# Vision transformer layer: image tokenizer, causal attention and tree-routed feed-forward network

A Trainium2 kernel in raw Bass, and a series of changes to it. Each change is traced through the code, then its result is given.

The kernel tokenizes 16 images of 256 positions, runs 12-head causal attention on each, and then a 21-node tree feed-forward stage over all 32 row tiles. Five engine programs in one block run side by side and meet only at semaphores: the tensor engine transposes and multiplies into eight PSUM banks, ScalarE and the vector engine evacuate them, Pool prepares operands, and DMAs move data. In the closing part the vector engine finishes the tree coefficients `CO` in three row groups and raises `co_ok` once per group. The tensor engine then transposes `CO` in four rounds into the banks named by `CT_BANK`, copies on the vector engine and ScalarE bring them to `CF`, and four rounds of `output` multiply them by `WEX` and add the tokens in `HT`. `own_residual` handles the last image, reading its projection and its logits from `BANK[MA]` and raising `h2_ok` to 16.

## The inputs

The reference program's inputs, by name, type and shape:

~~~text
x: float32 [16, 3, 64, 64]
L0_tok_W0: float32 [64, 48]
L0_tok_b0: float32 [64]
L0_tok_W1: float32 [64, 192]
L0_tok_b1: float32 [64]
L0_tok_W2: float32 [64, 768]
L0_tok_b2: float32 [64]
L0_tok_Wf: float32 [192, 192]
L0_tok_bf: float32 [192]
L0_tok_idx0: int32 [4096]
L0_tok_idx1: int32 [1024]
L0_tok_idx2: int32 [256]
L0_attn_W_attn: float32 [192, 576]
L0_attn_b_attn: float32 [576]
L0_attn_W_proj: float32 [192, 192]
L0_attn_b_proj: float32 [192]
L0_ffn_weights_in: float32 [21, 192]
L0_ffn_weights_out: float32 [21, 192]
~~~

## The kernel

This version passes the check below. Parts that the changes do not touch are left out, as marked.

~~~python
import concourse.bass as bass
from concourse import mybir
from contextlib import ExitStack
B, CH, IMG = 16, 3, 64
GP, EMB = 16, 64
D = 3 * EMB
S = IMG * IMG // GP
P = 128
TT = S // P
NT = B * TT
H, HS = 12, 16
HALF = D // 2
F0, F1, F2 = CH, 4 * CH, 16 * CH
T1, T2 = S // 4, S // 16
NODES = 21
NP = 32
QD = 4
BLOCKS = 2 * D // P
NQ = NT // QD
NA, NB = 4 * QD, 6 * QD
COLS = 22
CHILDREN = 10
EPS = 1e-5
PARTS = 3
KQ = 6 * HS
KM = KQ + 2
G = 3
HG = H // G
SU = 9
VRING, RING = 4, 4
REST = D - P
SQ = 32
SCALE = 0.25
LOWEST = -3.0e38
ROUNDS = (slice(2, 3), slice(0, 2))
TERMS = (((0, 1, 2), (3, 4), (5,)), ((0, 3, 5), (1, 4), (2,)))
def after(engine, semaphore, count):
    if count > 0:
        engine.wait_ge(semaphore, count)
class Image:
    def __init__(self, pair, off):
        self.pair, self.off = pair, off
        number = off if isinstance(pair, int) else None
        self.first, self.second, self.late, self.last = number == 0, number == 1, number == B - 2, number == B - 1
    def __add__(self, n):
        return Image(self.pair, self.off + n)
    def __sub__(self, n):
        return Image(self.pair, self.off - n)
    def count(self, per, more=0):
        return self.pair * (2 * per) + (self.off * per + more)
def vit_tower_kernel(nc, x0, x1, x2, ix0, ix1, ix2, w0, w1t, w2t, wft, bcol, bf,
                     wa, bqk, bvc, wp, bp, wint, wext, wpt, identf, identb, maskv, interp, onesk,
                     out):
    fp32, bf16, i32 = mybir.dt.float32, mybir.dt.bfloat16, mybir.dt.int32
    ALU = mybir.AluOpType
    ACT = mybir.ActivationFunctionType
    AX = mybir.AxisListType
    ctx = ExitStack()
    with ctx:
        def sb(name, shape, dt=fp32):
            return ctx.enter_context(nc.sbuf_tensor(name, shape, dt))
        def sem(name):
            return ctx.enter_context(nc.semaphore(name))
        ID = sb("ID", [P, P])
        CARRY = sb("CARRY", [1, 2])
        WARM = sb("WARM", [1, 3])
        IDB = sb("IDB", [P, P], bf16)
        MASKV = sb("MASKV", [P, S], bf16)
        W0S = sb("W0S", [EMB, GP * F0])
        W1S = sb("W1S", [HALF, 2, EMB])
        W2S = sb("W2S", [2 * F2, GP // 2, EMB])
        WFS = sb("WFS", [P, 3, D])
        WQ = sb("WQ", [P, 2, 2 * P])
        WV = sb("WV", [P, 2, P + D])
        WP = sb("WP", [P, 3, D + NP])
        WPT = sb("WPT", [HALF, 2, 3 * P])
        WEX = sb("WEX", [P, D])
        WIN = sb("WIN", [HALF, 2, NP])
        BC = sb("BC", [P, 3])
        BFB = sb("BFB", [P, D])
        BQK = sb("BQK", [P, BLOCKS])
        BVC = sb("BVC", [P, 2])
        BP = sb("BP", [P, D])
        BPV = sb("BPV", [P, D])
        I0 = sb("I0", [P, TT * GP], i32)
        I1 = sb("I1", [P, GP // 2], i32)
        I2 = sb("I2", [P, 2], i32)
        C0 = sb("C0", [GP * F0, D])
        HT = sb("HT", [P, NT, D])
        ST = sb("ST", [P, NT, 6])
        MV = sb("MV", [P, NT, 2])
        VE = sb("VE", [P, NT])
        SD = sb("SD", [P, NT])
        RSTD = sb("RSTD", [P, NT])
        NMR = sb("NMR", [P, NT])
        XN = sb("XN", [P, TT, D])
        XNT = sb("XNT", [P, 2, S])
        PART = [sb(f"PART{i}", [P, BLOCKS, S], bf16) for i in range(2 * PARTS)]
        RES = sb("RES", [P, BLOCKS, S])
        QS = [sb(f"QS{i}", [KM, H, S], bf16) for i in range(RING - 1)]
        KS = [sb(f"KS{i}", [KM, H, S], bf16) for i in range(RING - 1)]
        VA = [sb(f"VA{i}", [P, TT, H, 32]) for i in range(VRING)]
        MX = sb("MX", [P, TT, H])
        MP = sb("MP", [P, TT, 2, H], bf16)
        MT = sb("MT", [2 * H, S], bf16)
        OB = sb("OB", [P, G, S // SQ, SQ])
        RC = sb("RC", [P, G, S // SQ])
        ON = sb("ON", [P, (S + P) // SQ, SQ])
        ONT = sb("ONT", [P, S + P])
        ST2 = sb("ST2", [P, TT, 6])
        with ExitStack() as early:
            tok = lambda name, shape, dt=fp32: early.enter_context(nc.sbuf_tensor(name, shape, dt))
# ... lines 113 to 120 left out
            LHB = tok("LHB", [P, TT, P])
            LH = tok("LH", [P, NT, P])
            RH = tok("RH", [P, B, D])
        PT = sb("PT", [P, SU, 512])
        QS.append(sb("QSL", [KM, H, S], bf16))
        KS.append(sb("KSL", [KM, H, S], bf16))
        JUNK = sb("JUNK", [P, 6 * 512], bf16)
        WIC = sb("WIC", [HALF, 2, NP])
        X2T = [sb(f"X2T{i}", [HALF, 2, QD * P]) for i in range(2)]
        LGT = [sb(f"LGT{i}", [P, P]) for i in range(2)]
        LG = sb("LG", [P, NT, NP])
        GE = sb("GE", [P, NT, COLS])
        SL = sb("SL", [P, NT, COLS])
        RE = sb("RE", [P, NT, COLS])
        TW = sb("TW", [P, NT, COLS - CHILDREN])
        CO = sb("CO", [P, NT, NP])
        CF = sb("CF", [P, NT // 2 // QD, 2, P])
        BANK = [ctx.enter_context(nc.psum_tensor(f"bank{i}", [P, 512], fp32)) for i in range(8)]
# ... lines 139 to 157 left out
        m_in = sem("m_in")
        rc_ok, on_ok, ont_ok, pj_ps, h2_ok = [
            sem(n) for n in ("rc_ok", "on_ok", "ont_ok", "pj_ps", "h2_ok")]
        lgt_ok, lt_ps, wpf_ps, wpf_ok = [sem(n) for n in ("lgt_ok", "lt_ps", "wpf_ps", "wpf_ok")]
        sum_ps, wic_ok, tree_init, lga_ok, lgd_ok, sl_ok, slc_ok, x2d_ok = [
            sem(n) for n in ("sum_ps", "wic_ok", "tree_init", "lga_ok", "lgd_ok", "sl_ok", "slc_ok", "x2d_ok")]
        gn_ok, pw_ok, ls_ok, tw_ok = sem("gn_ok"), sem("pw_ok"), sem("ls_ok"), sem("tw_ok")
        rw_ok, pool_tree = sem("rw_ok"), sem("pool_tree")
        oa_ok, od_ok = sem("oa_ok"), sem("od_ok")
        st2_ok, mv2_ok = sem("st2_ok"), sem("mv2_ok")
        ld_ones = sem("ld_ones")
        bpv_ps, bpv_ok, hb_ok = sem("bpv_ps"), sem("bpv_ok"), sem("hb_ok")
        x2t_ps, x2t_ok, lg_ps, ge_ok, tree = [
            sem(n) for n in ("x2t_ps", "x2t_ok", "lg_ps", "ge_ok", "tree")]
        co_ok, cot_ps, cfd_ok, cfa_ok, o_ps = [
            sem(n) for n in ("co_ok", "cot_ps", "cfd_ok", "cfa_ok", "o_ps")]
        out_ok = sem("out_ok")
        N_FIRST, N_CONST, N_LATE, N_TREE = 9, 5, 6, 2
        S_BANK = [0, 1]
        T_BANK = [2, 3]
        O_BANK = [4, 5]
        MA, MB = 6, 7
        W_BANK = [O_BANK[0], O_BANK[0], MA]
        OUT_BANK = [0, 1, 2, 3]
        CT_BANK = [O_BANK[1], O_BANK[0], MB, MA]
        ROWS_A, ROWS_B, ROWS_AB, ROWS_C = slice(0, NA), slice(NA, NB), slice(0, NB), slice(NB, NT)
        OWN = slice(NT - TT, NT)
        ROUNDS_OUT = NT // (2 * QD)
        PAIRS = B // 2
        ORDER = ((0, 0), (0, 1), (0, 2), (0, 3), (1, 0), (0, 4), (0, 5), (0, 6), (0, 7)) + tuple((1, q) for q in range(1, PAIRS))
        HEADS, SECOND, OTHERS = slice(0, 2 * TT), slice(2 * TT, 4 * TT), slice(4 * TT, NT)
        def parts(b):
            return PART[PARTS * (b.off % 2):PARTS * (b.off % 2 + 1)]
        def logit_bank(k):
            return BANK[MB if k % 2 else O_BANK[1]]
        def token_bank(i):
            if i < 2 * 4:
                return BANK[(MB, MA)[i % 2]]
            return BANK[{8: 0, 9: 1, 10: MB, 11: O_BANK[1], 12: 0, 13: 1, 14: MA, 15: 1}[i]]
        def copied(i):
            return (x2d_ok, i - 9) if 10 <= i < 14 else (x2t_ok, i + 1 if i < 10 else i - 3)
        block = ctx.enter_context(nc.Block())
        @block.sync
        def _(sp):
            for t, src in ((I2, ix2), (I1, ix1), (I0, ix0)):
                sp.dma_start(t[:, :], src).then_inc(ld_idx, 16)
# ... lines 204 to 226 left out
            def stack(f, w, n):
                sp.wait_ge((p0_ok, p1_ok, p2_ok)[n], f.count(2, 2))
                dst = (QS, KS)[w][f.off % RING]
                for k in TERMS[w][n]:
                    sp.dma_start(dst[HS * k:HS * (k + 1), :, :].rearrange("r h s -> r (h s)"),
                                 parts(f)[n][EMB * w:EMB * (w + 1), :, :].rearrange("p m s -> p (m s)")).then_inc(stacked[w][f.off % 2], 16)
            def maxima(b):
                sp.wait_ge(mt_ok, b.count(1, 1))
                sp.dma_start(QS[b.off % RING][KQ:KM, :, :], MT[:, :]).then_inc(m_in, 16)
# ... lines 236 to 251 left out
            for k in range(ROUNDS_OUT - 1):
                sp.wait_ge(od_ok, 2 * (k + 1))
                sp.wait_ge(oa_ok, 2 * (k + 1))
                sp.dma_start(out[2 * QD * k * P:2 * QD * (k + 1) * P, :].rearrange("(t p) d -> p t d", p=P),
                             HT[:, 2 * QD * k:2 * QD * (k + 1), :]).then_inc(out_ok, 16)
            last_rows = out[NB * P:, :].rearrange("(h j p) d -> j p h d", p=P, h=2)
            for n in range(2):
                for j, done in ((n, od_ok), (2 + n, oa_ok)):
                    sp.wait_ge(done, 2 * (ROUNDS_OUT - 1) + n + 1)
                    sp.dma_start(last_rows[j], HT[:, NB + j:NT:QD, :]).then_inc(out_ok, 16)
            sp.wait_ge(out_ok, 16 * (ROUNDS_OUT - 1 + QD))
        @block.gpsimd
        def _(pool):
            pool.memset(CARRY[:, :], 0.0).then_inc(carry_init, 1)
            pool.memset(WARM[:, :], 1.0).then_inc(carry_init, 1)
            pool.wait_ge(carry_init, 2)
            pool.wait_ge(ld_idx, 48)
# ... lines 269 to 277 left out
            def low(b, w):
                pool.wait_ge(p1_ok, b.count(2, w + 1))
                pool.tensor_tensor(parts(b)[2][:, ROUNDS[w], :], RES[:, ROUNDS[w], :], parts(b)[1][:, ROUNDS[w], :], ALU.subtract).then_inc(p2_ok, 1)
            def biased(b):
                pool.wait_ge(xn_ok, b.count(1, 1))
                if b.first:
                    pool.wait_ge(bpv_ok, 1)
                hv = HT[:, TT * b.off:TT * (b.off + 1), :]
                pool.tensor_tensor(hv, hv, BPV[:, :].rearrange("p (a d) -> p a d", a=1).broadcast_to([P, TT, D]), ALU.add).then_inc(hb_ok, 1)
# ... lines 287 to 297 left out
            def max_parts(b):
                pool.wait_ge(max_ok, b.count(SU, SU))
                if not b.first:
                    pool.wait_ge(mt_ps, b.off)
                pool.tensor_copy(MP[:, :, 0, :], MX[:, :, :]).then_inc(mh_ok, 1)
                pool.wait_ge(mh_ok, b.count(1, 1))
                pool.tensor_tensor(MP[:, :, 1, :], MX[:, :, :], MP[:, :, 0, :], ALU.subtract).then_inc(mp_ok, 1)
# ... lines 305 to 335 left out
            for n in range(B):
                step(Image(0, n))
            pool.memset(CO[:, :, :], 0.0).then_inc(tree_init, 1)
            for g in range(G):
                causal(Image(0, B - 1), g, 0)
                causal(Image(0, B - 1), g, 1)
            steps = [0]
            def link(ins):
                steps[0] += 1
                ins.then_inc(pool_tree, 1)
                pool.wait_ge(pool_tree, steps[0])
            def scaled(rows):
                n = rows.stop - rows.start
                pool.tensor_tensor(SL[:, rows, :], LG[:, rows, 0:COLS],
                                   RSTD[:, rows].rearrange("p (t a) -> p t a", a=1).broadcast_to([P, n, COLS]), ALU.mult).then_inc(sl_ok, 1)
# ... lines 351 to 383 left out
        def _(act):
            act.dma_start(ID[:, :], identf).then_inc(ld_first, 16)
            for h in range(2):
                act.dma_start(W2S[h * F2:(h + 1) * F2, :, :],
# ... lines 388 to 397 left out
            def filters(t):
                nc.scalar.copy(lh[:, :, t, :], LHB[:, t, :].rearrange("k (a n) -> k a n", a=1).broadcast_to([P, B, P])).then_inc(lhb_ok, 1)
            act.wait_ge(ld_interp, 16)
            filters(0)
# ... lines 402 to 409 left out
            act.wait_ge(pe_a, 6)
            nc.scalar.copy(Z2[:, :, :], BANK[1][:, 0:2 * D].rearrange("p (a d) -> p a d", a=2)).then_inc(act_a, 1)
            act.wait_ge(dve_d, 2)
            nc.scalar.copy(RH[0:GP * F0, :, :], C0[:, :].rearrange("p (a d) -> p a d", a=1).broadcast_to([GP * F0, B, D])).then_inc(rhc_ok, 1)
            def patches_t(t, q):
                act.wait_ge(pt_ps, 4 * t + q + 1)
                nc.scalar.copy(lh[0:GP * F0, 4 * q:4 * q + 4, t, :],
                               BANK[q % 2][0:GP * F0, :].rearrange("k (b n) -> k b n", b=4)).then_inc(lh_ok, 1)
# ... lines 418 to 424 left out
            def tokens(t, q):
                n = ORDER.index((t, q))
                act.wait_ge(ht_ps, n + 1)
                nc.scalar.copy(HT[:, :, :].rearrange("p (b t) d -> p b t d", t=TT)[:, 2 * q:2 * q + 2, t, :],
                               BANK[2 + n % 2][:, 0:2 * D].rearrange("p (b d) -> p b d", b=2)).then_inc(ht_ok, 1)
            def deviations(round_, tiles):
                act.wait_ge(var_ok, round_)
                nc.scalar.activation(SD[:, tiles], VE[:, tiles], ACT.Sqrt).then_inc(sd_ok, 1)
            def front(b):
                act.wait_ge(xt_ps, b.count(1, 1))
                nc.scalar.copy(XNT[:, :, :], BANK[O_BANK[1]][:, :].rearrange("p (k s) -> p k s", k=2)).then_inc(xnt_ok, 1)
            def norm(b):
                act.wait_ge(nmr_ok, 2 if b.off < 4 else 3)
                act.wait_ge(xt_ps, b.count(1))
                for t in range(TT):
                    k = TT * b.off + t
                    ins = nc.scalar.activation(XN[:, t, :], HT[:, k, :], ACT.Identity, bias=NMR[:, k:k + 1], scale=RSTD[:, k:k + 1])
                ins.then_inc(xn_ok, 1)
            def values(b):
                act.wait_ge(v_ps, b.count(1, 1))
                if b.first:
                    act.wait_ge(va_init, 2 * VRING)
                if b.off >= VRING:
                    act.wait_ge(av_ps, (b - VRING + 1).count(3))
                nc.scalar.copy(VA[b.off % VRING][:, :, :, 0:HS], BANK[O_BANK[1]][:, 0:2 * D].rearrange("p (t h d) -> p t h d", t=TT, h=H)).then_inc(v_ok, 1)
            def first_part(b, w):
                act.wait_ge((third_ps, q_ps)[w], b.count(1, 1))
                if b.off >= 2 and w == 0:
                    for i in range(2):
                        act.wait_ge(stacked[i][b.off % 2], 6 * 16 * (b.off // 2))
                bank, blocks = (BANK[MB], (0, 1)) if w else (BANK[MA], (2,))
                for n, m in enumerate(blocks):
                    ins = nc.scalar.activation(parts(b)[0][:, m, :], bank[:, n * S:(n + 1) * S], ACT.Identity, bias=BQK[:, m:m + 1])
                ins.then_inc(p0_ok, 1)
            def middle(b, w):
                act.wait_ge(r_ok, b.count(2, w + 1))
                nc.scalar.copy(parts(b)[1][:, ROUNDS[w], :], RES[:, ROUNDS[w], :]).then_inc(p1_ok, 1)
            def exp(b, par, v):
                act.wait_ge(st_ps, b.count(SU, v + 1))
                if not b.first and v % 3 == 0:
                    act.wait_ge(av_ps, (b - 1).count(3, v // 3 + 1))
                nc.scalar.activation(PT[:, v, :], BANK[T_BANK[(SU * par + v) % 2]][:, :], ACT.Exp, scale=SCALE).then_inc(exp_ok, 1)
            def maxima(b):
                act.wait_ge(mt_ps, b.count(1, 1))
                nc.scalar.mul(MT[:, :], BANK[O_BANK[1]][0:2 * H, 0:S // 2].bitcast(bf16), -1.0).then_inc(mt_ok, 1)
            def tokens_t(i):
                act.wait_ge(x2t_ps, B if i == B - 2 else i + 1)
                after(act, lg_ps, i // 2 - 1)
                nc.scalar.copy(X2T[i // 2 % 2][:, :, i % 2 * S:(i % 2 + 1) * S], token_bank(i)[0:HALF, :].rearrange("p (c s) -> p c s", c=2)).then_inc(x2t_ok, 1)
            def logits_t(k):
                act.wait_ge(lg_ps, k + 1)
                after(act, lt_ps, k - 1)
                nc.scalar.copy(LGT[k % 2][:, :], logit_bank(k)[:, 0:P]).then_inc(lgt_ok, 1)
            def logits_back(k):
                act.wait_ge(lt_ps, k + 1)
                nc.scalar.copy(LG[:, QD * k:QD * (k + 1), :], logit_bank(k)[:, P:2 * P].rearrange("p (t n) -> p t n", t=QD)).then_inc(lga_ok, 1)
            def step(b, par):
                f, d = b + 2, b - 1
# ... lines 483 to 568 left out
            tokens(1, 2)
            front(second)
            deviations(2, SECOND)
            tokens(1, 3)
            tokens(1, 4)
            first_part(second, 0)
            first_part(second, 1)
            middle(second, 0)
            middle(second, 1)
            values(second)
            first_step()
            for n in range(1, B - 2):
                step(Image(0, n), n % 2)
            for n in range(B - 2, B):
                closing_step(Image(0, n), n % 2)
            last = Image(0, B - 1)
            def gelu(u, rows):
                act.wait_ge(*((sl_ok, u) if u < 3 else (slc_ok, 1)))
                nc.scalar.activation(GE[:, rows, :], SL[:, rows, :], ACT.Gelu).then_inc(ge_ok, 1)
            def coefficients_t(k):
                act.wait_ge(cot_ps, 2 * (k + 1))
                nc.scalar.copy(CF[:, k, :, :], BANK[CT_BANK[k]][:, 0:2 * P].rearrange("p (h n) -> p h n", h=2)).then_inc(cfa_ok, 1)
            def output(k):
                act.wait_ge(o_ps, k + 1)
                for j in (2, 3):
                    nc.scalar.copy(HT[:, 2 * QD * k + j:2 * QD * (k + 1):QD, :], BANK[OUT_BANK[j]][:, 0:2 * D].rearrange("p (h d) -> p h d", h=2)).then_inc(oa_ok, 1)
            tokens_t(8)
            tokens_t(9)
            for v in range(5):
                exp(last, 1, v)
            logits_t(4)
            for v in range(5, 8):
                exp(last, 1, v)
            logits_t(5)
            exp(last, 1, 8)
            tokens_t(14)
            tokens_t(15)
            logits_t(6)
            deviations(4, ROWS_AB)
            logits_t(7)
            gelu(1, ROWS_A)
            gelu(2, ROWS_B)
            nc.scalar.activation(WARM[:, 0:1], WARM[:, 1:2], ACT.Sqrt)
            deviations(5, ROWS_C)
            nc.scalar.activation(WARM[:, 2:3], WARM[:, 1:2], ACT.Gelu)
            gelu(3, ROWS_C)
            coefficients_t(1)
            output(0)
            coefficients_t(2)
            output(1)
            coefficients_t(3)
            output(2)
            output(3)
        @block.vector
        def _(dve):
            for i in range(VRING):
                nc.vector.memset(VA[i][:, :, :, HS + 1:32], 0.0).then_inc(va_init, 1)
                nc.vector.memset(VA[i][:, :, :, HS:HS + 1], 1.0).then_inc(va_init, 1)
            dve.wait_ge(ld_first, 16 * N_FIRST)
            dve.wait_ge(pe_d, 1)
            nc.vector.tensor_tensor(BFB[:, :], BANK[2][:, 0:D], BFB[:, :], ALU.add).then_inc(dve_d, 1)
            dve.wait_ge(pe_d, 2)
            nc.vector.tensor_copy(C0[:, :], BANK[3][0:GP * F0, 0:D]).then_inc(dve_d, 1)
            for n, q in enumerate((0, 2)):
                dve.wait_ge(pe_d, 3 + n)
                nc.vector.tensor_copy(G1T[:, :, 4 * q:4 * q + 4, :],
                                      BANK[4 + q][0:HALF, :].rearrange("p (b g t) -> p g b t", b=4, g=2)).then_inc(dve_d, 1)
            def sums(q):
                dve.wait_ge(pe_d, 5 + q)
                nc.vector.tensor_tensor(RH[T1:P, 2 * q:2 * q + 2, :], BANK[4 + q % 4][T1:P, 0:2 * D].rearrange("p (b d) -> p b d", b=2),
                                        BFB[T1:P, :].rearrange("p (a d) -> p a d", a=1).broadcast_to([T1, 2, D]), ALU.add).then_inc(dve_d, 1)
            done = [0]
            def statistics(t, q):
                dve.wait_ge(ht_ok, ORDER.index((t, q)) + 1)
                for b in (2 * q, 2 * q + 1):
                    nc.vector.bn_stats(ST[:, TT * b + t, :], HT[:, TT * b + t, :]).then_inc(stat, 1)
                    done[0] += 1
            def variances(tiles):
                nc.vector.tensor_scalar(VE[:, tiles], MV[:, tiles, 1], EPS, None, ALU.add).then_inc(var_ok, 1)
            def aggregate(tiles):
                dve.wait_ge(stat, done[0])
                for k in range(tiles.start, tiles.stop):
                    nc.vector.bn_aggr(MV[:, k, :], ST[:, k, :]).then_inc(stat, 1)
                    done[0] += 1
                dve.wait_ge(stat, done[0])
                variances(tiles)
            def rstd(round_, tiles):
                dve.wait_ge(sd_ok, round_)
                nc.vector.reciprocal(RSTD[:, tiles], SD[:, tiles]).then_inc(rstd_ok, 1)
                dve.wait_ge(rstd_ok, round_)
                nc.vector.scalar_tensor_tensor(NMR[:, tiles], MV[:, tiles, 0], -1.0, RSTD[:, tiles], ALU.mult, ALU.mult).then_inc(nmr_ok, 1)
# ... lines 660 to 682 left out
            def rest(b, w):
# ... lines 684 to 686 left out
                elif not b.first:
                    dve.wait_ge(p2_ok, (b - 1).count(2, w + 1))
                bank, blocks = (BANK[MB], (0, 1)) if w else (BANK[MA], (2,))
                for n, m in enumerate(blocks):
                    ins = nc.vector.scalar_tensor_tensor(RES[:, m, :], bank[:, n * S:(n + 1) * S], BQK[:, m:m + 1], parts(b)[0][:, m, :],
                                                         ALU.add, ALU.subtract)
                ins.then_inc(r_ok, 1)
            def heads_by_token(b, late):
# ... lines 695 to 697 left out
                if late:
                    src, dst = BANK[MA][:, 0:S], OB[:, 2, :, :]
                    nc.vector.transpose(dst.rearrange("p b r -> p (b r)"), src).then_inc(ot_ok, 1)
                else:
                    src, dst = BANK[O_BANK[0]][:, :], OB[:, 0:2, :, :]
                    nc.vector.transpose(dst.rearrange("p g b r -> p (g b r)"), src).then_inc(ot_ok, 1)
            def over_sums(b):
                dve.wait_ge(ot_ok, b.count(2, 2))
                nc.vector.reciprocal(RC[:, :, :], OB[:, :, :, HS]).then_inc(rc_ok, 1)
            def heads_by_row(b):
                dve.wait_ge(on_ok, b.count(2, 2))
                if not b.first:
                    dve.wait_ge(pj_ps, (b - 1).count(1, 1))
                nc.vector.transpose(ONT[:, :], ON[:, :, :].rearrange("p b r -> p (b r)")).then_inc(ont_ok, 1)
            def residual(b):
                dve.wait_ge(pj_ps, b.count(1, 1))
                dve.wait_ge(hb_ok, b.count(1, 1))
                hv = HT[:, TT * b.off:TT * (b.off + 1), :]
                nc.vector.tensor_tensor(hv, BANK[MA][:, 0:2 * D].rearrange("p (t d) -> p t d", t=2), hv, ALU.add).then_inc(h2_ok, 1)
            def residual_statistics(b):
                dve.wait_ge(h2_ok, b.count(1, 1))
                for t in range(TT):
                    nc.vector.bn_stats(ST2[:, t, :], HT[:, TT * b.off + t, :]).then_inc(st2_ok, 1)
                dve.wait_ge(st2_ok, b.count(2, 2))
                for t in range(TT):
                    nc.vector.bn_aggr(MV[:, TT * b.off + t, :], ST2[:, t, :]).then_inc(mv2_ok, 1)
            def centre():
                dve.wait_ge(ld_late, 16 * N_LATE)
                dve.wait_ge(sum_ps, 1)
                nc.vector.scalar_tensor_tensor(WIC[:, :, :], BANK[O_BANK[1]][0:HALF, 0:2 * NP].rearrange("p (c n) -> p c n", c=2), -1.0 / D, WIN[:, :, :],
                                               ALU.mult, ALU.add).then_inc(wic_ok, 1)
            def folded():
                dve.wait_ge(wpf_ps, 1)
                nc.vector.tensor_copy(WP[:, :, D:], BANK[O_BANK[1]][:, 2 * NP:5 * NP].rearrange("p (n k) -> p n k", n=3)).then_inc(wpf_ok, 1)
            def step(b, par):
                f, d = b + 2, b - 1
# ... lines 734 to 796 left out
            def first_low():
                dve.wait_ge(p1_ok, 2)
                dve.wait_ge(p2_ok, 1)
                nc.vector.tensor_tensor(PART[2][:, ROUNDS[1], :], RES[:, ROUNDS[1], :], PART[1][:, ROUNDS[1], :], ALU.subtract).then_inc(p2_ok, 1)
# ... lines 801 to 811 left out
            dve.wait_ge(bpv_ps, 1)
            nc.vector.tensor_tensor(BPV[:, :], BANK[O_BANK[0]][:, 0:D], BP[:, :], ALU.add).then_inc(bpv_ok, 1)
            statistics(0, 4)
            statistics(0, 5)
# ... lines 816 to 836 left out
            def link(ins):
                links[0] += 1
                ins.then_inc(tree, 1)
                dve.wait_ge(tree, links[0])
            def copy_logits(k):
                dve.wait_ge(lt_ps, k + 1)
                nc.vector.tensor_copy(LG[:, QD * k:QD * (k + 1), :], logit_bank(k)[:, P:2 * P].rearrange("p (t n) -> p t n", t=QD)).then_inc(lgd_ok, 1)
            def tokens_t(i):
                dve.wait_ge(x2t_ps, i + 1)
                dve.wait_ge(lg_ps, i // 2 - 1)
                nc.vector.tensor_copy(X2T[i // 2 % 2][:, :, i % 2 * S:(i % 2 + 1) * S], token_bank(i)[0:HALF, :].rearrange("p (c s) -> p c s", c=2)).then_inc(x2d_ok, 1)
            def own_rstd(round_, rows):
                dve.wait_ge(sd_ok, round_)
                nc.vector.reciprocal(RSTD[:, rows], SD[:, rows]).then_inc(rstd_ok, 1)
            def scaled(rows):
                n = rows.stop - rows.start
                nc.vector.tensor_tensor(SL[:, rows, :], LG[:, rows, 0:COLS],
                                        RSTD[:, rows].rearrange("p (t a) -> p t a", a=1).broadcast_to([P, n, COLS]), ALU.mult).then_inc(slc_ok, 1)
# ... lines 855 to 863 left out
            def visits(rows):
                link(nc.vector.reduce_sum(RE[:, rows, 21:22].rearrange("p t a -> p (t a)"), RE[:, rows, 15:20], AX.X))
                nc.vector.tensor_scalar(RE[:, rows, 21:22], RE[:, rows, 21:22], -1.0, 6.0, ALU.mult, ALU.add).then_inc(rw_ok, 1)
            def products(u, rows):
# ... lines 868 to 871 left out
                links[0] += 1
                link(nc.vector.tensor_tensor(CO[:, rows, 1:2 * CHILDREN + 1].rearrange("p t (n c) -> p t n c", c=2),
                                             GE[:, rows, 0:CHILDREN].rearrange("p t (n c) -> p t n c", c=1).broadcast_to([P, m, CHILDREN, 2]),
                                             RE[:, rows, 1:2 * CHILDREN + 1].rearrange("p t (n c) -> p t n c", c=2), ALU.mult))
            def last_node(rows):
                nc.vector.reduce_sum(CO[:, rows, 20:21].rearrange("p t a -> p (t a)"), TW[:, rows, :], AX.X).then_inc(co_ok, 1)
            def own_heads(wide):
                part, cols = (slice(0, 2), slice(0, S)) if wide else (slice(2, 3), slice(S, S + P))
                dve.wait_ge(ot_ok, 2 * B - 1 if wide else 2 * B)
                link(nc.vector.reciprocal(RC[:, part, :], OB[:, part, :, HS]))
                if wide:
                    src, sums = OB[:, 0:2, :, 0:HS], RC[:, 0:2, :].rearrange("p g (b a) -> p g b a", a=1).broadcast_to([P, 2, S // SQ, HS])
                    dst = ON[:, 0:S // SQ, :].rearrange("p b (g d) -> p g b d", g=2)
                else:
                    src, sums = OB[:, 2, :, 0:HS].rearrange("p (t b) d -> p t b d", t=TT), RC[:, 2, :].rearrange("p (t b a) -> p t b a", t=TT, a=1).broadcast_to([P, TT, P // SQ, HS])
                    dst = ON[:, S // SQ:, :].rearrange("p b (t d) -> p t b d", t=TT)
                link(nc.vector.tensor_tensor(dst, src, sums, ALU.mult))
                nc.vector.transpose(ONT[:, cols], ON[:, :, :].rearrange("p b r -> p (b r)")[:, cols]).then_inc(ont_ok, 1)
            def own_residual():
                dve.wait_ge(pj_ps, B)
                dve.wait_ge(hb_ok, B)
                dve.wait_ge(x2t_ps, B)
                rows = BANK[MA][:, 0:2 * (D + NP)].rearrange("p (t d) -> p t d", t=TT)
                nc.vector.tensor_tensor(LG[:, OWN, :], rows[:, :, D:], LG[:, OWN, :], ALU.add).then_inc(ls_ok, 1)
                hv = HT[:, OWN, :]
                nc.vector.tensor_tensor(hv, rows[:, :, 0:D], hv, ALU.add).then_inc(h2_ok, 1)
            def coefficients_t(k):
                dve.wait_ge(cot_ps, 2 * (k + 1))
                nc.vector.tensor_copy(CF[:, k, :, :], BANK[CT_BANK[k]][:, 0:2 * P].rearrange("p (h n) -> p h n", h=2)).then_inc(cfd_ok, 1)
            def output(k):
                dve.wait_ge(o_ps, k + 1)
                for j in (0, 1):
                    h = HT[:, 2 * QD * k + j:2 * QD * (k + 1):QD, :]
                    nc.vector.tensor_tensor(h, BANK[OUT_BANK[j]][:, 0:2 * D].rearrange("p (h d) -> p h d", h=2), h, ALU.add).then_inc(od_ok, 1)
            tokens_t(10)
            tokens_t(11)
            heads_by_row(before)
            tokens_t(12)
            tokens_t(13)
            residual(before)
            residual_statistics(before)
            dve.wait_ge(mv2_ok, 2 * 12)
            variances(ROWS_AB)
            copy_logits(4)
            dve.wait_ge(lga_ok, 4)
            walk(ROWS_A)
            visits(ROWS_A)
            copy_logits(5)
            heads_by_token(last, False)
            own_heads(True)
# ... lines 922 to 949 left out
        def _(pe):
            def second_t(q):
                for j in range(4):
                    ins = nc.tensor.transpose(BANK[q][0:2 * F2, j * P:(j + 1) * P], G2[:, :, 4 * q + j], ID[:, :])
                ins.then_inc(pe_a, 1)
            def first_t(q):
                for j in range(4):
                    ins = nc.tensor.transpose(BANK[4 + q][0:HALF, j * P:(j + 1) * P], G1[:, :, 4 * q + j], ID[:, :])
                ins.then_inc((pe_d, pe_a)[q % 2], 1)
            def patches_t(t, q):
# ... lines 960 to 966 left out
                for j in range(4):
                    ins = nc.tensor.transpose(BANK[q % 2][0:GP * F0, j * P:(j + 1) * P], G0[:, t, :, 4 * q + j], ID[:, :])
                ins.then_inc(pt_ps, 1)
            def sums(q):
# ... lines 971 to 1022 left out
            def xn_t(b):
# ... lines 1024 to 1026 left out
                else:
                    pe.wait_ge(v_ok, b.off)
                bank = BANK[O_BANK[1]]
                for k in range(2):
                    for t in range(TT):
                        ins = nc.tensor.transpose(bank[:, k * S + t * P:k * S + (t + 1) * P], XN[:, t, k * REST:k * REST + P], ID[:, :])
                ins.then_inc(xt_ps, 1)
            def queries_wide(b):
                pe.wait_ge(xnt_ok, b.count(1, 1))
                if not b.first:
                    pe.wait_ge(r_ok, b.count(2))
                for m in range(2):
                    nc.tensor.matmul(BANK[MB][:, m * S:(m + 1) * S], WQ[:, 0, m * P:(m + 1) * P],
                                     XNT[:, 0, :], start=m == 0, stop=False, skip_group_check=True)
            def values_wide(b):
                pe.wait_ge(xnt_ok, b.count(1, 1))
                after(pe, mt_ok, b.off - 2)
                for t in range(TT):
                    nc.tensor.matmul(BANK[O_BANK[1]][:, t * D:(t + 1) * D], XNT[:, 1, t * P:(t + 1) * P], WV[:, 0, P:], start=t == 0, stop=False, skip_group_check=True)
            def third_wide(b):
                if b.off >= 4:
                    pe.wait_ge(ot_ok, (b - 4).count(2, 2))
                nc.tensor.matmul(BANK[MA][:, 0:S], WV[:, 0, 0:P], XNT[:, 1, :], start=True, stop=False, skip_group_check=True)
            def narrow(b):
                for x in range(2):
                    q = nc.tensor.matmul(BANK[MB][:, x * S:(x + 1) * S], WQ[REST:P, 1, x * P:(x + 1) * P],
                                         XNT[REST:P, 1, :], start=False, stop=True, skip_group_check=True)
                    v = nc.tensor.matmul(BANK[O_BANK[1]][:, x * D:(x + 1) * D], XNT[0:REST, 0, x * P:(x + 1) * P], WV[0:REST, 1, P:],
                                         start=False, stop=True, skip_group_check=True)
                q.then_inc(q_ps, 1)
# ... lines 1057 to 1067 left out
            def project_wide(n):
                for t in range(TT):
                    nc.tensor.matmul(BANK[MA][:, t * n:(t + 1) * n], ONT[:, t * P:(t + 1) * P], WP[:, 0, 0:n], start=t == 0, stop=False, skip_group_check=True)
            def project_rest(n):
                for t in range(TT):
                    ins = nc.tensor.matmul(BANK[MA][:, t * n:(t + 1) * n], ONT[:, S:S + P], WP[:, 1 + t, 0:n], start=False, stop=True, skip_group_check=True)
                ins.then_inc(pj_ps, 1)
            def keep_busy(bank, count):
                for _ in range(count):
                    nc.tensor.matmul(bank[:, 0:D], WP[:, 0, 0:P], WP[:, 0, 0:D], start=True, stop=True)
# ... lines 1078 to 1130 left out
            def weighted(b, par, g):
# ... lines 1132 to 1134 left out
                if g == 2:
                    if b.first:
                        pe.wait_ge(r_ok, 7)
                    else:
                        pe.wait_ge(h2_ok, b.off)
                if g == 0:
                    pe.wait_ge(v_ok, b.count(1, 1))
# ... lines 1142 to 1165 left out
            def tokens_t(i):
                if i < B - 1:
                    pe.wait_ge(h2_ok, i + 1)
                else:
                    pe.wait_ge(hb_ok, B)
# ... lines 1171 to 1209 left out
            def logits_back(k):
                pe.wait_ge(lgt_ok, k + 1)
                nc.tensor.transpose(logit_bank(k)[:, P:2 * P], LGT[k % 2][:, :], ID[:, :]).then_inc(lt_ps, 1)
            def step(b, par):
                f, d = b + 2, b - 1
# ... lines 1215 to 1313 left out
            def heads(b):
                queries_wide(b)
                third_wide(b)
                values_wide(b)
                narrow(b)
# ... lines 1319 to 1336 left out
            pe.wait_ge(ld_late, 16 * N_LATE)
            nc.tensor.matmul(BANK[O_BANK[0]][:, 0:D], BVC[:, 0:1].broadcast_to([P, P]), WP[:, 0, 0:D], start=True, stop=False)
            nc.tensor.matmul(BANK[O_BANK[0]][:, 0:D], BVC[:, 1:2].broadcast_to([P, P]), WP[:, 1, 0:D], start=False, stop=True).then_inc(bpv_ps, 1)
            pe.wait_ge(ld_const, 16 * N_CONST)
            patches_t(1, 2)
# ... lines 1342 to 1375 left out
            scores_t(last, 1, 6)
            weighted(last, 1, 0)
            scores_t(last, 1, 7)
            logits_back(5)
            tokens_t(15)
            scores_t(last, 1, 8)
            weighted(last, 1, 1)
            tokens_t(14)
            logits(6)
            pe.wait_ge(x2t_ok, 11)
            weighted(last, 1, 2)
            logits_back(6)
            logits(7)
            pe.wait_ge(ont_ok, B)
            pe.wait_ge(ot_ok, 2 * B)
            project_wide(D + NP)
            logits_back(7)
            pe.wait_ge(ont_ok, B + 1)
            project_rest(D + NP)
            def coefficients_t(k):
                for n in (2 * k, 2 * k + 1):
                    ins = nc.tensor.transpose(BANK[CT_BANK[k]][:, n % 2 * P:(n % 2 + 1) * P], CO[:, QD * n:QD * (n + 1), :].rearrange("p t n -> p (t n)"), ID[:, :])
                    ins.then_inc(cot_ps, 1)
            def tokens_in(k):
                for j in (2, 3):
                    if k == 0:
                        pe.wait_ge(exp_ok, last.count(SU, SU))
                    else:
                        pe.wait_ge(oa_ok, 2 * (k - 1) + j - 1)
                    for h in range(2):
                        nc.tensor.matmul(BANK[OUT_BANK[j]][:, h * D:(h + 1) * D], ID[:, :], HT[:, 2 * QD * k + QD * h + j, :], start=h == 0, stop=False, skip_group_check=True)
            def output(k):
                pe.wait_ge(*((cfa_ok, k) if k else (cfd_ok, 1)))
                if k == 0:
                    pe.wait_ge(*copied(14))
                    pe.wait_ge(*copied(15))
                else:
                    pe.wait_ge(od_ok, 2 * k)
                for h in range(2):
                    for j in range(QD):
                        ins = nc.tensor.matmul(BANK[OUT_BANK[j]][:, h * D:(h + 1) * D], CF[NP * j:NP * j + NODES, k, h, :], WEX[NP * j:NP * j + NODES, :],
                                               start=h == 0 and j < 2, stop=h == 1 or j > 1, skip_group_check=True)
                ins.then_inc(o_ps, 1)
            pe.wait_ge(tree_init, 1)
            tokens_in(0)
            pe.wait_ge(lgd_ok, 3)
            pe.wait_ge(co_ok, 1)
            coefficients_t(0)
            coefficients_t(1)
            pe.wait_ge(lgd_ok, 4)
            pe.wait_ge(co_ok, 2)
            coefficients_t(2)
            output(0)
            tokens_in(1)
            output(1)
            pe.wait_ge(h2_ok, B)
            pe.wait_ge(co_ok, 3)
            coefficients_t(3)
            tokens_in(2)
            output(2)
            tokens_in(3)
            output(3)
def _interp(length):
    import numpy as np
    pos = np.clip((np.arange(S, dtype=np.float32) + np.float32(0.5)) * np.float32(length / S) - np.float32(0.5), 0, length - 1)
    lo = np.floor(pos).astype(np.int32)
    hi = np.minimum(lo + 1, length - 1)
    w = (pos - lo).astype(np.float32)
    m = np.zeros((length, S), np.float32)
    np.add.at(m, (lo, np.arange(S)), np.float32(1) - w)
    np.add.at(m, (hi, np.arange(S)), w)
    return m
def kernel(x, L0_tok_W0, L0_tok_b0, L0_tok_W1, L0_tok_b1, L0_tok_W2, L0_tok_b2, L0_tok_Wf, L0_tok_bf,
           L0_tok_idx0, L0_tok_idx1, L0_tok_idx2, L0_attn_W_attn, L0_attn_b_attn, L0_attn_W_proj, L0_attn_b_proj,
           L0_ffn_weights_in, L0_ffn_weights_out):
    import numpy as np
    import concourse.bacc as bacc
    from concourse.bass_utils import run_bass_kernel_spmd
    x = np.asarray(x)
    def patches(p):
        h = IMG // p
        t = x.reshape(B, CH, h, p, h, p).transpose(2, 4, 3, 5, 1, 0)
        return t.reshape(h * h, B * p * p * CH)
    def by_width(a):
        n = a.ndim - 1
        by = a.reshape(a.shape[:-1] + (2, H // BLOCKS, BLOCKS, HS))
        return by.transpose(*range(n), n + 2, n, n + 3, n + 1).reshape(a.shape)
    def by_lane(a, n):
        h = a.reshape((G, HG, HS) + a.shape[1:])
        rows = np.zeros((HG, 2, HS) + a.shape[1:], np.float32)
        if n == 0:
            rows[:, 0], rows[:, 1] = h[0], h[1]
        else:
            rows[:, n - 1] = h[2]
        return rows.reshape((P,) + a.shape[1:])
# ... lines 1471 to 1478 left out
    arrays = {
# ... lines 1480 to 1489 left out
        "wint": np.concatenate([win[0:20], win[9:10], win[20:21], np.zeros((NP - COLS, D), np.float32)]).T,
        "wext": np.concatenate([wout, np.zeros((NP - NODES, D), np.float32)] * QD),
        "wpt": wp.T,
        "identf": np.eye(P, dtype=np.float32), "identb": np.eye(P, dtype=np.float32).astype(bf16),
# ... lines 1494 to 1499 left out
    args = [nc.dram_tensor(n, a.shape, mybir.dt.from_np(a.dtype), kind="ExternalInput").ap() for n, a in arrays.items()]
    out = nc.dram_tensor("out", (B * S, D), mybir.dt.float32, kind="ExternalOutput").ap()
# ... lines 1502 to 1505 left out
~~~

## The check

Each version is built for the chip and then run in the instruction-level simulator with its race detector on. The run must end, and the outputs must be finite and agree with the reference within bounds. A version can fail by a data race (a PSUM bank conflict among them), a semaphore race, a deadlock, NaN or inf, wrong values, a read of memory that it has not written, or a refusal by the build. The simulator fills memory that was never written with NaN and refuses most reads of bytes that still belong to an earlier tile.

## Change 1, to the kernel above

~~~diff
--- before.py
+++ after.py
@@ -63,7 +63,7 @@
             return ctx.enter_context(nc.semaphore(name))
         ID = sb("ID", [P, P])
         CARRY = sb("CARRY", [1, 2])
-        WARM = sb("WARM", [1, 3])
+        WARM = sb("WARM", [1, 2])
         IDB = sb("IDB", [P, P], bf16)
         MASKV = sb("MASKV", [P, S], bf16)
         W0S = sb("W0S", [EMB, GP * F0])
@@ -179,7 +179,7 @@
         MA, MB = 6, 7
         W_BANK = [O_BANK[0], O_BANK[0], MA]
         OUT_BANK = [0, 1, 2, 3]
-        CT_BANK = [O_BANK[1], O_BANK[0], MB, MA]
+        CT_BANK = [O_BANK[1], MB]
         ROWS_A, ROWS_B, ROWS_AB, ROWS_C = slice(0, NA), slice(NA, NB), slice(0, NB), slice(NB, NT)
         OWN = slice(NT - TT, NT)
         ROUNDS_OUT = NT // (2 * QD)
@@ -587,7 +587,7 @@
                 nc.scalar.activation(GE[:, rows, :], SL[:, rows, :], ACT.Gelu).then_inc(ge_ok, 1)
             def coefficients_t(k):
                 act.wait_ge(cot_ps, 2 * (k + 1))
-                nc.scalar.copy(CF[:, k, :, :], BANK[CT_BANK[k]][:, 0:2 * P].rearrange("p (h n) -> p h n", h=2)).then_inc(cfa_ok, 1)
+                nc.scalar.copy(CF[:, k, :, :], BANK[CT_BANK[k // 2]][:, k % 2 * 2 * P:(k % 2 + 1) * 2 * P].rearrange("p (h n) -> p h n", h=2)).then_inc(cfa_ok, 1)
             def output(k):
                 act.wait_ge(o_ps, k + 1)
                 for j in (2, 3):
@@ -610,7 +610,7 @@
             gelu(2, ROWS_B)
             nc.scalar.activation(WARM[:, 0:1], WARM[:, 1:2], ACT.Sqrt)
             deviations(5, ROWS_C)
-            nc.scalar.activation(WARM[:, 2:3], WARM[:, 1:2], ACT.Gelu)
+            nc.scalar.activation(WARM[:, 0:1], WARM[:, 1:2], ACT.Gelu)
             gelu(3, ROWS_C)
             coefficients_t(1)
             output(0)
@@ -897,7 +897,7 @@
                 nc.vector.tensor_tensor(hv, rows[:, :, 0:D], hv, ALU.add).then_inc(h2_ok, 1)
             def coefficients_t(k):
                 dve.wait_ge(cot_ps, 2 * (k + 1))
-                nc.vector.tensor_copy(CF[:, k, :, :], BANK[CT_BANK[k]][:, 0:2 * P].rearrange("p (h n) -> p h n", h=2)).then_inc(cfd_ok, 1)
+                nc.vector.tensor_copy(CF[:, k, :, :], BANK[CT_BANK[k // 2]][:, k % 2 * 2 * P:(k % 2 + 1) * 2 * P].rearrange("p (h n) -> p h n", h=2)).then_inc(cfd_ok, 1)
             def output(k):
                 dve.wait_ge(o_ps, k + 1)
                 for j in (0, 1):
@@ -1394,7 +1394,7 @@
             project_rest(D + NP)
             def coefficients_t(k):
                 for n in (2 * k, 2 * k + 1):
-                    ins = nc.tensor.transpose(BANK[CT_BANK[k]][:, n % 2 * P:(n % 2 + 1) * P], CO[:, QD * n:QD * (n + 1), :].rearrange("p t n -> p (t n)"), ID[:, :])
+                    ins = nc.tensor.transpose(BANK[CT_BANK[k // 2]][:, n % QD * P:(n % QD + 1) * P], CO[:, QD * n:QD * (n + 1), :].rearrange("p t n -> p (t n)"), ID[:, :])
                     ins.then_inc(cot_ps, 1)
             def tokens_in(k):
                 for j in (2, 3):
@@ -1428,11 +1428,11 @@
             output(0)
             tokens_in(1)
             output(1)
-            pe.wait_ge(h2_ok, B)
             pe.wait_ge(co_ok, 3)
             coefficients_t(3)
             tokens_in(2)
             output(2)
+            pe.wait_ge(h2_ok, B)
             tokens_in(3)
             output(3)
 def _interp(length):
~~~

The change packs the coefficient transposes two rounds to a bank, lets both WARM activations write column 0, and moves the h2_ok wait to just before tokens_in(3). Two things are to be checked: whether transposes into a shared CT_BANK bank never conflict with the copies into CF that read it, and whether the two writes of WARM[:, 0:1] are properly ordered.

With `CT_BANK = [O_BANK[1], MB]`, rounds k = 0 and k = 1 both go to bank 5, where transposes n = 0 to 3 fill columns 0 to 511. The tensor engine calls `coefficients_t(0)` and `coefficients_t(1)` with no wait between them. The vector copy of round 0 is released by `cot_ps` at 2, while n = 2 and n = 3 may still be writing that bank. This place is at fault.

The Sqrt into `WARM[:, 0:1]` has no `then_inc`, so no semaphore of its own marks its completion. Between it and the Gelu into the same element stand only the `var_ok` wait and the activation of `deviations(5, ROWS_C)`, and the Gelu does not wait for that activation's `sd_ok`. Queue order is no substitute: the Trainium skill, "ScalarE: Activation LUTs", states that back-to-back ACTIVATEs overlap.

The two writes of `WARM` are therefore a data race. ScalarE's program reaches this pair ahead of `coefficients_t(1)`, its first copy from a shared bank, so within that program this fault comes first; against the vector copy the printed lines fix no order, and either fault is a data race. The element is warm-up scratch; only the ordering rule is broken there.

Verdict: it fails with a data race.

Result: the version failed with a data race.

~~~text
RaceCondition: Single-core race (core 0)
WRITE(WARM) without proper synchronization with prior op WRITE(WARM) which is Activation instruction #376, but this WRITE is only synchronized with Activation instructions through #373.
Prior Instruction I-2096 : ACT Activation out=[dt.float32@WARM_set:[[2, 1], [1, 1]]] in=[dt.float32@WARM_set+1:[[2, 1], [1, 1]], 0, 1, 0] func=ActivationFunctionType.Sqrt 
Current Instruction I-2099 : ACT Activation out=[dt.float32@WARM_set:[[2, 1], [1, 1]]] in=[dt.float32@WARM_set+1:[[2, 1], [1, 1]], 0, 1, 0] func=ActivationFunctionType.Gelu 
~~~

## Change 2, to the kernel above

~~~diff
--- before.py
+++ after.py
@@ -897,7 +897,7 @@
                 nc.vector.tensor_tensor(hv, rows[:, :, 0:D], hv, ALU.add).then_inc(h2_ok, 1)
             def coefficients_t(k):
                 dve.wait_ge(cot_ps, 2 * (k + 1))
-                nc.vector.tensor_copy(CF[:, k, :, :], BANK[CT_BANK[k]][:, 0:2 * P].rearrange("p (h n) -> p h n", h=2)).then_inc(cfd_ok, 1)
+                nc.vector.tensor_copy(CF[:, k, :, :], BANK[CT_BANK[k // 2]][:, k % 2 * 2 * P:(k % 2 + 1) * 2 * P].rearrange("p (h n) -> p h n", h=2)).then_inc(cfd_ok, 1)
             def output(k):
                 dve.wait_ge(o_ps, k + 1)
                 for j in (0, 1):
@@ -1428,7 +1428,6 @@
             output(0)
             tokens_in(1)
             output(1)
-            pe.wait_ge(h2_ok, B)
             pe.wait_ge(co_ok, 3)
             coefficients_t(3)
             tokens_in(2)
~~~

The change makes the vector engine's coefficients_t index CT_BANK by k // 2 with a column half, and drops the tensor engine's h2_ok wait. Two things are to be checked: whether co_ok at 3 implies that own_residual has finished with BANK[MA] and HT[:, OWN], and whether that coefficients_t reads what was transposed for every k it is called with.

`coefficients_t(3)` transposes `CO` rows 24 to 31 into `BANK[MA]` after `co_ok` reaches 3, and the third increment is `last_node` on those rows. Their products use `GE`, which `gelu(3, ROWS_C)` writes after `slc_ok` reaches 1. The vector `scaled` behind `slc_ok` multiplies `LG` by `RSTD`, rows 30 and 31 being `OWN`. That `LG` is the first sum of `own_residual`. That `RSTD` goes back through `deviations(5, ROWS_C)` and `variances` to `residual_statistics`, which waits for `h2_ok` at 16, the increment on the second sum. Both sums are thus finished when `co_ok` is 3. `tokens_in(3)`, reading rows 26, 27, 30 and 31, stands behind the same wait.

ScalarE calls its own copy for k = 1, 2 and 3, while `output(0)` waits for `(cfd_ok, 1)`, so the vector function serves k = 0. There `k // 2` is 0 and `k % 2 * 2 * P` is 0, giving bank 5, columns 0 to 255. Transposes n = 0 and 1 write exactly those columns, and the copy waits for `cot_ps` at 2. Round 1 goes to bank 4.

Verdict: it passes the check.

Result: the version passed the check.

## Change 3, on top of change 2

~~~diff
--- before.py
+++ after.py
@@ -610,7 +610,7 @@
             gelu(2, ROWS_B)
             nc.scalar.activation(WARM[:, 0:1], WARM[:, 1:2], ACT.Sqrt)
             deviations(5, ROWS_C)
-            nc.scalar.activation(WARM[:, 2:3], WARM[:, 1:2], ACT.Gelu)
+            nc.scalar.activation(WARM[:, 0:1], WARM[:, 1:2], ACT.Gelu)
             gelu(3, ROWS_C)
             coefficients_t(1)
             output(0)
@@ -1428,6 +1428,7 @@
             output(0)
             tokens_in(1)
             output(1)
+            pe.wait_ge(h2_ok, B)
             pe.wait_ge(co_ok, 3)
             coefficients_t(3)
             tokens_in(2)
~~~

The change makes the Gelu warm-up activation write WARM[:, 0:1] instead of WARM[:, 2:3], and puts the tensor engine's h2_ok wait back before the co_ok wait for 3. Two things are to be checked: whether the Sqrt and Gelu writes of WARM[:, 0:1] are properly ordered, and whether h2_ok reaches B without any tensor instruction issued after the restored wait.

The Sqrt activation writes `WARM[:, 0:1]` and carries no `then_inc`, so no semaphore of its own marks its completion. Next in ScalarE's program come the wait of `deviations(5, ROWS_C)` for `var_ok` at 5, which the vector engine raises, and an activation that raises `sd_ok`. The Gelu then writes the same element without waiting for `sd_ok`. The Trainium skill, "ScalarE: Activation LUTs", states that back-to-back ACTIVATEs overlap, so their place in the queue does not make one finish before the next begins. The two writes of `WARM` are an unordered write after write.

For the other place, the version it starts from already holds the tensor engine at this point for `co_ok` at 3. That count rests on `gelu(3, ROWS_C)`, on `RSTD` of rows 24 to 31, and so on `residual_statistics`, which waits for `h2_ok` at 16. The restored wait asks for an earlier event and cannot deadlock.

The check therefore ends in a data race on `WARM`. No printed line reads the element; the ordering rule is what breaks.

Verdict: it fails with a data race.

Result: the version failed with a data race.

~~~text
RaceCondition: Single-core race (core 0)
WRITE(WARM) without proper synchronization with prior op WRITE(WARM) which is Activation instruction #376, but this WRITE is only synchronized with Activation instructions through #373.
Prior Instruction I-2096 : ACT Activation out=[dt.float32@WARM_set:[[3, 1], [1, 1]]] in=[dt.float32@WARM_set+1:[[3, 1], [1, 1]], 0, 1, 0] func=ActivationFunctionType.Sqrt 
Current Instruction I-2099 : ACT Activation out=[dt.float32@WARM_set:[[3, 1], [1, 1]]] in=[dt.float32@WARM_set+1:[[3, 1], [1, 1]], 0, 1, 0] func=ActivationFunctionType.Gelu 
~~~

## Change 4, to the kernel above

~~~diff
--- before.py
+++ after.py
@@ -1394,7 +1394,7 @@
             project_rest(D + NP)
             def coefficients_t(k):
                 for n in (2 * k, 2 * k + 1):
-                    ins = nc.tensor.transpose(BANK[CT_BANK[k]][:, n % 2 * P:(n % 2 + 1) * P], CO[:, QD * n:QD * (n + 1), :].rearrange("p t n -> p (t n)"), ID[:, :])
+                    ins = nc.tensor.transpose(BANK[CT_BANK[k // 2]][:, n % QD * P:(n % QD + 1) * P], CO[:, QD * n:QD * (n + 1), :].rearrange("p t n -> p (t n)"), ID[:, :])
                     ins.then_inc(cot_ps, 1)
             def tokens_in(k):
                 for j in (2, 3):
@@ -1433,6 +1433,7 @@
             coefficients_t(3)
             tokens_in(2)
             output(2)
+            pe.wait_ge(h2_ok, B)
             tokens_in(3)
             output(3)
 def _interp(length):
~~~

The change makes the tensor engine's coefficients_t place two rounds in each bank, indexed by k // 2 and n % QD, and adds an h2_ok wait before tokens_in(3). Two things are to be checked: whether the copies into CF read the banks and columns those transposes write, and whether transposes into a bank never conflict with a copy still reading it.

`CT_BANK` is still `[O_BANK[1], O_BANK[0], MB, MA]`, that is banks 5, 4, 7 and 6. The transposes now use `CT_BANK[k // 2]`: rounds 0 and 1 go to bank 5 and rounds 2 and 3 to bank 4. The copies still read `CT_BANK[k]`, columns 0 to 255. Round 0 matches, but rounds 1, 2 and 3 are read from banks 4, 7 and 6, which do not hold them. That is a fault of values, which a comparison of the outputs would show.

An earlier fault lies in bank 5. The tensor engine issues n = 0 to 3 without a wait between `coefficients_t(0)` and `coefficients_t(1)`, at columns 0, 128, 256 and 384. `output(0)` waits for `cfd_ok`, so the vector engine copies round 0, and its wait is `cot_ps` at 2. That covers n = 0 and 1 only; n = 2 and 3 are unordered against its read. The Trainium skill, "PSUM — Partial Sum Buffer", says two engines collide in one bank and quadrant even at disjoint columns. The copy of round 0 races with those transposes during execution, before any comparison.

Verdict: it fails with a data race.

Result: the version failed with a data race.

~~~text
PsumBankConflict: PSUM bank conflict (core 0): DVE READ(bank5) and the earlier PE WRITE(bank5) both use PSUM bank 5, partitions 0-31, and nothing orders them: the earlier instruction is PE instruction #1785 and engine DVE is only synchronized with PE instructions through #1783. Two engines may not access one 2048-byte PSUM bank within the same 32-partition quadrant at the same time, reads included and whether or not their bytes overlap (here partitions 0-127 on PE and 0-127 on DVE): the bank is one single-ported RAM per partition and the hardware does not arbitrate. On trn2 the NEFF runs to completion and NRT reports TRAINIUM_NC_ERROR_TYPE_PSUM_COLLISION (NRT_EXEC_COMPLETED_WITH_ERR, code 1004), a colliding read can return corrupted data and a colliding Activation or DVE write is mostly dropped; measured for every pairing of a PE write, an Activation read or write and a DVE read or write in one block, clean across quadrants and across banks. Order the two with a semaphore wait, or put them on different banks. (neuron-cc's scheduler fences such pairs, in a pass concourse does not run; Tile serializes the accesses to each PSUM bank.)
[cut]
~~~
